# A change to a kernel

A Trainium2 kernel in raw Bass. Each change is traced through the code before it is run; then its result is given, and at the end why.

## The inputs

From the reference program:

~~~python
kernel_name = 'mk_decoder_preln_d4_seqx_r8_b6c9bd'
~~~

The reference program's inputs, by name, type and shape:

~~~text
x: float32 [16, 64, 256]
ctx_512: float32 [16, 64, 64]
L0_attn_Wq: float32 [192, 256]
L0_attn_Wk: float32 [192, 256]
L0_attn_Wv: float32 [384, 256]
L0_attn_Wb: float32 [6, 256]
L0_attn_Wa: float32 [6, 256]
L0_attn_A_log: float32 [6]
L0_attn_dt_bias: float32 [6]
L0_attn_conv_wq: float32 [192, 4]
L0_attn_conv_wk: float32 [192, 4]
L0_attn_conv_wv: float32 [384, 4]
L0_attn_Wg: float32 [384, 256]
L0_attn_norm_w: float32 [64]
L0_attn_Wo: float32 [256, 384]
L0_ffn_gate_w: float32 [256, 8]
L0_ffn_fc1_w: float32 [8, 256, 256]
L0_ffn_fc1_b: float32 [8, 256]
L0_ffn_fc2_w: float32 [8, 256, 256]
L0_ffn_fc2_b: float32 [8, 256]
L0_ffn_alpha: float32 [8]
L1_attn_Wa: float32 [64, 256]
L1_attn_ba: float32 [64]
L1_attn_Wb: float32 [64, 256]
L1_attn_bb: float32 [64]
L1_attn_Wout: float32 [256, 64]
L1_attn_bout: float32 [256]
L1_xattn_Wq: float32 [2048, 256]
L1_xattn_w_kc_q: float32 [16, 128, 192]
L1_xattn_w_kc_kv: float32 [16, 128, 64]
L1_xattn_W_qr: float32 [16, 192, 64]
L1_xattn_W_kr: float32 [16, 64, 64]
L1_xattn_Wo: float32 [256, 2048]
L1_ffn_Wg: float32 [8, 256, 256]
L1_ffn_Wu: float32 [8, 256, 256]
L1_ffn_Wd: float32 [8, 256, 256]
L1_ffn_Ga: float32 [2, 256, 64]
L1_ffn_Gb: float32 [2, 64, 256]
L1_ffn_Ua: float32 [2, 256, 64]
L1_ffn_Ub: float32 [2, 64, 256]
L1_ffn_Da: float32 [2, 256, 64]
L1_ffn_Db: float32 [2, 64, 256]
L1_ffn_Wr: float32 [256, 8]
L1_ffn_temperature: float32 [1]
L2_attn_Wq: float32 [16, 256, 16]
L2_attn_bq: float32 [16, 16]
L2_attn_Wk: float32 [16, 256, 16]
L2_attn_bk: float32 [16, 16]
L2_attn_Wv: float32 [16, 256, 16]
L2_attn_bv: float32 [16, 16]
L2_attn_Wo: float32 [256, 256]
L2_attn_bo: float32 [256]
L2_xattn_Wq: float32 [2048, 256]
L2_xattn_w_kc_q: float32 [16, 128, 192]
L2_xattn_w_kc_kv: float32 [16, 128, 64]
L2_xattn_W_qr: float32 [16, 192, 64]
L2_xattn_W_kr: float32 [16, 64, 64]
L2_xattn_Wo: float32 [256, 2048]
L2_ffn_weight: float32 [256, 256]
L2_ffn_scale: float32 [256]
L2_ffn_expert_masks: float32 [32, 256, 256]
L2_ffn_router_w: float32 [32, 256]
L3_attn_Wq_a: float32 [256, 192]
L3_attn_q_norm_w: float32 [192]
L3_attn_Wq_b: float32 [192, 3072]
L3_attn_Wk_rope: float32 [256, 64]
L3_attn_Wkv_a: float32 [256, 64]
L3_attn_kv_norm_w: float32 [64]
L3_attn_Wkv_b: float32 [64, 4096]
L3_attn_Wo: float32 [2048, 256]
L3_ffn_A: float32 [8, 64, 256]
L3_ffn_Bw: float32 [8, 256, 64]
L3_ffn_Wg: float32 [8, 256]
~~~

## The kernel

This version passes the check below. Parts that the changes do not touch are left out, as marked.

~~~python
from contextlib import ExitStack, contextmanager
import concourse.bass as bass
from concourse import mybir
P = 128
BATCH, SEQ, D = 16, 64, 256
TOK = BATCH * SEQ
NT = TOK // P
KC = D // P
BANK = 512
EPS_LN = 1e-5
ALU = mybir.AluOpType
ACT = mybir.ActivationFunctionType
AX = mybir.AxisListType
F32 = mybir.dt.float32
# ... lines 15 to 20 stand in the diff
    def __init__(self, tensor, cols):
        self.tensor, self.cols, self.at = tensor, cols, 0
    def take(self, *dims, rows=P, dt=F32):
        n = 1
        for d in dims:
            n *= d
        words = (n + 1) // 2 if dt == BF16 else n
        assert self.at + words <= self.cols, (self.at, words, self.cols)
        ap = self.tensor[0:rows, self.at:self.at + words]
        self.at += words
# ... lines 31 to 37 left out
    def clear(self):
        self.at = 0
class Named:
    pass
class Kit:
    @contextmanager
    def stage(self, *names):
        nc = self.nc
        self.serial += 1
        named = {n: nc.alloc_semaphore(f"{n}_{self.serial}") for n in names}
        if self.former:
            nc.clear_and_free_semaphores(self.former)
        self.former = list(named.values())
        with nc.Block() as block:
            yield block, named
class Chain:
    def __init__(self, eng, sem):
        self.eng, self.sem, self.n = eng, sem, 0
    def step(self, ins):
        self.n += 1
        ins.then_inc(self.sem, 1)
        self.eng.wait_ge(self.sem, self.n)
# ... lines 60 to 64 left out
def bc(ap, dim, n):
    lst = [list(p) for p in ap.ap]
    lst.insert(dim, [0, n])
    return bass.AP(tensor=ap.tensor, offset=ap.offset, ap=lst)
def constants(k):
    nc = k.nc
    causal = k.h.rearrange("p j d -> p (j d)")[:, 0:NT * SEQ]
    with k.stage("zeroed", "ident", "x_in", "causal_in", "halves") as (block, s):
        @block.sync
        def _(sp):
            sp.dma_start(k.x, k.dram["x"].rearrange("b t d -> (b t) d").rearrange("(j p) d -> p j d", p=P)).then_inc(s["x_in"], 16)
            sp.dma_start(causal, k.dram["const_causal"]).then_inc(s["causal_in"], 16)
            sp.dma_start(k.rev, k.dram["const_rev"]).then_inc(s["x_in"], 16)
            sp.wait_ge(s["x_in"], 32)
        @block.vector
        def _(dve):
            dve.wait_ge(s["causal_in"], 16)
            nc.vector.tensor_copy(k.causal, causal).then_inc(s["halves"], 1)
            dve.wait_ge(s["ident"], 1)
            nc.vector.tensor_copy(k.ident16, k.ident).then_inc(s["halves"], 1)
        @block.gpsimd
        def _(pool):
            nc.gpsimd.memset(k.ident, 0.0).then_inc(s["zeroed"], 1)
            pool.wait_ge(s["zeroed"], 1)
            nc.gpsimd.affine_select(out=k.ident, in_=k.ident, compare_op=ALU.not_equal, fill=1.0, base=0,
                                    pattern=[[-1, P]], channel_multiplier=1).then_inc(s["ident"], 1)
def layernorm(k, eps=EPS_LN):
    nc, x, h, hT, ps = k.nc, k.x, k.h, k.hT, k.ps
    stats, mv, std, rstd = k.nstats, k.nmv, k.nstd, k.nrstd
    with k.stage("stats", "aggr", "veps", "std", "rstd", "normed", "turned", "hT") as (block, s):
        @block.vector
        def _(dve):
# ... lines 97 to 106 left out
            for j in range(NT):
                nc.vector.tensor_scalar(h[:, j, :], x[:, j, :], mv[:, j, 0:1], rstd[:, j:j + 1],
                                        ALU.subtract, ALU.mult).then_inc(s["normed"], 1)
        @block.tensor
        def _(pe):
            for j in range(NT):
                pe.wait_ge(s["normed"], j + 1)
                for c in range(KC):
                    at = (j % 4) * P
                    last = nc.tensor.transpose(ps[:, (j // 4) * KC + c, at:at + P], h[:, j, c * P:(c + 1) * P], k.ident)
                last.then_inc(s["turned"], 1)
        @block.scalar
        def _(act):
            act.wait_ge(s["veps"], 1)
            nc.scalar.activation(std, std, ACT.Sqrt).then_inc(s["std"], 1)
            for half in range(2):
                act.wait_ge(s["turned"], 4 * half + 4)
                for c in range(KC):
                    nc.scalar.copy(hT[:, c, half * BANK:(half + 1) * BANK], ps[:, half * KC + c, :]).then_inc(s["hT"], 1)
NORM_SEMS = ("n_stats", "n_aggr", "n_veps", "n_std", "n_rstd", "n_normed", "n_turned", "n_hT")
def norm_front(k, s, dve, i):
    nc = k.nc
    for j in (2 * i, 2 * i + 1):
        nc.vector.bn_stats(k.nstats[:, j, :], k.x[:, j, :]).then_inc(s["n_stats"], 1)
    for j in (2 * i, 2 * i + 1):
        dve.wait_ge(s["n_stats"], j + 1)
        nc.vector.bn_aggr(k.nmv[:, j, :], k.nstats[:, j, :]).then_inc(s["n_aggr"], 1)
    dve.wait_ge(s["n_aggr"], 2 * i + 2)
    nc.vector.tensor_scalar(k.nstd[:, 2 * i:2 * i + 2], k.nmv[:, 2 * i:2 * i + 2, 1], EPS_LN, None, ALU.add).then_inc(s["n_veps"], 1)
def norm_back(k, s, dve, i):
    nc = k.nc
    dve.wait_ge(s["n_std"], i + 1)
    nc.vector.reciprocal(k.nrstd[:, 2 * i:2 * i + 2], k.nstd[:, 2 * i:2 * i + 2]).then_inc(s["n_rstd"], 1)
    dve.wait_ge(s["n_rstd"], i + 1)
    for j in (2 * i, 2 * i + 1):
        nc.vector.tensor_scalar(k.h[:, j, :], k.x[:, j, :], k.nmv[:, j, 0:1], k.nrstd[:, j:j + 1],
                                ALU.subtract, ALU.mult).then_inc(s["n_normed"], 1)
# ... lines 144 to 151 left out
    for jj in range(2):
# ... lines 153 to 180 left out
    return bass.AP(tensor=ap.tensor, offset=ap.offset, ap=[[0, n]] + [list(p) for p in ap.ap])
def stage_L1_attn(k, w):
    nc, ps = k.nc, k.ps
# ... lines 184 to 187 left out
    S = 64
# ... lines 189 to 207 left out
        def _(act):
            act.wait_ge(w.sem, w.loaded)
            for g, dst in enumerate((a, b)):
                act.wait_ge(s["proj"], g + 1)
                nc.scalar.activation(dst, ps[0:S, 2 * g:2 * g + 2, :].rearrange("p a b -> p (a b)"), ACT.Tanh,
                                     bias=w.bias[:, g:g + 1]).then_inc(s["tanh"], 1)
            norm_scalar_part(k, s, act, (0, 1))
        @block.gpsimd
        def _(pool):
            pool.wait_ge(w.sem, w.loaded)
            nc.gpsimd.tensor_tensor(k.h, k.h, bc(w.bout, 1, NT), ALU.add).then_inc(s["hb"], 1)
            pool.wait_ge(s["hb"], 1)
            nc.gpsimd.tensor_tensor(k.x, k.x, k.h, ALU.add).then_inc(s["xh"], 1)
# ... lines 221 to 238 left out
GQA_KV, GQA_G, GQA_D = 8, 4, 8
# ... lines 240 to 245 left out
    for row in range(4):
# ... lines 247 to 253 left out
def stage_gqa(k, w):
    nc, ps, x = k.nc, k.ps, k.x
# ... lines 256 to 259 left out
    pr = k.work.take(2, 16, SEQ)
    pT = k.work.take(2, 8, P)
    mx = k.work.take(2, 16)
# ... lines 263 to 265 left out
    scale = float(GQA_D) ** -0.5
# ... lines 267 to 269 left out
    with k.stage("hzero", "hd", "spread", "vzero", "vones", "vals", "scored", "maxed", "centred", "expd", "turned", "copied",
                 "pv", "rsum", "normed", "added", *NORM_SEMS) as (block, s):
        @block.tensor
        def _(pe):
# ... lines 274 to 283 left out
            def turn(u):
                pe.wait_ge(s["expd"], u + 1)
                if u >= 1:
                    pe.wait_ge(s["copied"], 2 * u)
                for n in range(8):
                    last = nc.tensor.transpose(ps[:, 4 + n // 4, (n % 4) * P:(n % 4 + 1) * P],
                                               pr[:, u % 2, 2 * n:2 * n + 2, :].rearrange("p a t -> p (a t)"), k.ident)
                last.then_inc(s["turned"], 1)
# ... lines 292 to 392 left out
                nc.vector.tensor_tensor(xv, xv, ob.rearrange("p (c f) -> p c f", c=2), ALU.add).then_inc(s["added"], 1)
# ... lines 394 to 419 left out
        self.pr = room.take(3, NT, SEQ)
        self.mx = room.take(2, NT)
# ... lines 422 to 425 left out
def attend(k, block, s, t, key_rows, q_of, q_hooks, scale, causal=None, turn_banks=(2, 3)):
    nc, ps, x = k.nc, k.ps, k.x
    @block.tensor
    def _(pe):
        def scores(h):
# ... lines 431 to 437 left out
            for b in range(BATCH):
                tok, at = b * SEQ, (b // 2) * SEQ
# ... lines 440 to 444 left out
        def turn(h):
            pe.wait_ge(s["probs"], h + 1)
            gap = 1 if turn_banks[0] == turn_banks[1] else 2
            if h >= gap:
                pe.wait_ge(s["copied"], h + 1 - gap)
            for jp in range(4):
                last = nc.tensor.transpose(ps[:, turn_banks[h % 2], jp * P:(jp + 1) * P],
                                           t.pr[:, h % 3, 2 * jp:2 * jp + 2, :].rearrange("p a t -> p (a t)"), k.ident)
            last.then_inc(s["turned"], 1)
# ... lines 454 to 516 left out
    def _(dve):
        def normalise(dve, g):
            pr = t.pr[:, g % 3, :, :]
# ... lines 520 to 526 left out
        for h in range(NH + 2):
# ... lines 528 to 534 left out
            pr = t.pr[:, g % 3, :, :]
            mx, sm, rs = t.mx[:, g % 2, :], t.sm[:, g % 2, :], t.rs[:, g % 2, :]
# ... lines 537 to 550 left out
            nc.vector.tensor_tensor(xv, xv, ps[:, (0, 1, 4, 5)[i], :], ALU.add).then_inc(s["added"], 1)
# ... lines 552 to 557 left out
    w.table = r.take(2, 2, SEQ, rows=96)
# ... lines 559 to 586 left out
def fold_cross(k, w, t, c1, nf, qf):
    nc, ps = k.nc, k.ps
# ... lines 589 to 592 left out
    with k.stage("vzero", "vals", "c1", "c1s", "c2", "c2s", "nf", "nfs", "pm", "pms", "qf", "qfs", "rope", "dup", "kkT", "kks") as (block, s):
# ... lines 594 to 659 left out
        def _(pool):
            nc.gpsimd.memset(t.kvt, 0.0).then_inc(s["vzero"], 1)
# ... lines 662 to 680 left out
        def _(dve):
# ... lines 682 to 695 left out
                nc.vector.tensor_copy(t.kvt[rows, :, jj, :], w.raw[rows, :, :]).then_inc(s["vals"], 1)
# ... lines 697 to 708 left out
            for jp in range(4):
                at = (jp % 2) * 256
                nc.vector.tensor_copy(kkv[:, jp], ps[:, 6 + jp // 2, at:at + 256].rearrange("p (b j t) -> p b j t", b=2, j=2)).then_inc(s["kks"], 1)
def stage_L1_xattn(k, w):
    nc, ps = k.nc, k.ps
# ... lines 714 to 723 left out
    k.work.at = mark
# ... lines 725 to 748 left out
    nc, ps = k.nc, k.ps
# ... lines 750 to 758 left out
    w.region.at = 2 * 2 * SEQ
# ... lines 760 to 811 left out
        def _(pool):
            for v in range(2 * NH):
                pool.wait_ge(s["cosed"], v + 1)
                pool.wait_ge(s["sined"], v + 1)
                nc.gpsimd.tensor_tensor(ro[:, v % 2, :, :], ro[:, v % 2, :, :], sn, ALU.add).then_inc(s["roped"], 1)
# ... lines 817 to 851 left out
def stage_L3_attn(k, w):
    nc, ps = k.nc, k.ps
# ... lines 854 to 869 left out
        def _(pe):
            pe.wait_ge(w.sem, w.loaded)
            for j in range(NT):
                for c in range(KC):
                    last = nc.tensor.matmul(ps[:, j, 0:384], k.hT[:, c, j * P:(j + 1) * P], w.all[:, c, :],
                                            start=c == 0, stop=c == KC - 1)
                last.then_inc(s["lat"], 1)
# ... lines 877 to 907 left out
    with k.stage("vzero", "t_qn", "t_km", "c_qn", "c_km", "c_lat", "t_kv", "nope", "noped", "pm", "pms", "kvs") as (block, s):
# ... lines 909 to 940 left out
        def _(pool):
            nc.gpsimd.memset(kvt, 0.0).then_inc(s["vzero"], 1)
        @block.scalar
        def _(act):
            for g in range(4):
                act.wait_ge(s["pm"], g + 1)
                nc.scalar.copy(pm[:, 2 * g:2 * g + 2, :].rearrange("p a d -> p (a d)"), ps[:, 7, :]).then_inc(s["pms"], 1)
        @block.vector
        def _(dve):
# ... lines 950 to 968 left out
            for jj in range(2):
                rows = slice(64 * jj, 64 * jj + 64)
                nc.vector.tensor_copy(kvt[rows, :, jj, :], ps[rows, 0, :].rearrange("p (n d) -> p n d", d=DH)).then_inc(s["kvs"], 1)
    w.region.at = w.mark
    t = Latent(w.region, k.work, kk, kvt, pm, Region(k.h.rearrange("p j d -> p (j d)"), NT * D))
    hi = slice(64, 128)
    with k.stage("q_top", "cosed", "sined", *CORE_SEMS) as (block, s):
# ... lines 976 to 987 left out
        def act_q(act, v):
# ... lines 989 to 992 left out
            nc.scalar.copy(qb[0:64, h % 3, (v % 2) * BANK:(v % 2 + 1) * BANK], ps[0:64, 0, :]).then_inc(s["q_top"], 1)
# ... lines 994 to 1006 left out
        def _(pool):
            for v in range(2 * NH):
                q = qb[hi, (v // 2) % 3, (v % 2) * BANK:(v % 2 + 1) * BANK]
                pool.wait_ge(s["q_top"], v + 1)
                pool.wait_ge(s["cosed"], v + 1)
                pool.wait_ge(s["sined"], v + 1)
                nc.gpsimd.tensor_tensor(q, q, sn[hi, :], ALU.add).then_inc(s["q_ready"], 1)
        attend(k, block, s, t, lambda h: (0, P), lambda h: qb[:, h % 3, :],
               {"pe": lambda pe, h: pe_q(pe, 2 * h), "pe_b": lambda pe, h: pe_q(pe, 2 * h + 1),
                "act": lambda act, h: act_q(act, 2 * h), "act_b": lambda act, h: act_q(act, 2 * h + 1),
                "dve": lambda dve, h: dve_q(dve, 2 * h), "dve_b": lambda dve, h: dve_q(dve, 2 * h + 1), "ready": lambda h: 2 * h + 2}, 192 ** -0.5, causal=k.causal)
# ... lines 1018 to 1031 stand in the diff
    chain.step(nc.vector.tensor_reduce(mx, logits, AX.X, ALU.max))
    nc.vector.tensor_tensor(pr, logits, bc(mx, 2, E), ALU.subtract).then_inc(s["shifted"], 1)
    dve.wait_ge(s["exps"], 1)
    chain.step(nc.vector.tensor_reduce(sm, pr, AX.X, ALU.add))
    chain.step(nc.vector.reciprocal(sm, sm))
    chain.step(nc.vector.tensor_tensor(pr, pr, bc(sm, 2, E), ALU.mult))
def route_logits(k, pe, w_router, E, bank, sem):
    for j in range(NT):
        for c in range(KC):
            last = k.nc.tensor.matmul(k.ps[:, bank, j * E:(j + 1) * E], k.hT[:, c, j * P:(j + 1) * P],
# ... lines 1042 to 1056 left out
def stage_L0_ffn(k, w):
    nc, ps, x, E = k.nc, k.ps, k.x, 8
    k.work.clear()
    r = k.work
    pr, sel, sel2, rest, comb = (r.take(NT, E) for _ in range(5))
    f = First(r, E)
    mx, sm = r.take(NT), r.take(NT)
    act1 = r.take(2, KC, TOK)
    combT = r.take(TOK, rows=E)
    h_top, h_rest = k.rounded.take(KC, TOK, dt=F32R), k.rounded.take(KC, TOK, dt=F32R)
    w_top, w_rest = k.rounded.take(2, KC, P, dt=F32R), k.rounded.take(2, KC, P, dt=F32R)
    half_weights = lambda q: w.fc1[:, q // 2, :, (q % 2) * P:(q % 2 + 1) * P]
    with k.stage("h_top", "h_rest", "w_top", "w_rest", "logits", "shifted", "exps", "chain", "comb", "combT", "cT", "h1", "gelu", "y", "acc", "bias", "biased",
# ... lines 1070 to 1073 left out
        def _(pe):
            pe.wait_ge(w.sem, w.loaded)
            route_logits(k, pe, w.gate, E, 7, s["logits"])
            for e in range(E + 1):
                if e < E:
                    for m in range(2):
                        q = 2 * e + m
                        pe.wait_ge(s["w_rest"], q + 1)
                        if e == 0:
                            pe.wait_ge(s["h_rest"], KC)
# ... lines 1084 to 1105 left out
                if e >= 1:
                    pe.wait_ge(s["gelu"], 4 * e)
                    for i in range(4):
                        if e >= 2:
                            pe.wait_ge(s["acc"], 8 * (e - 2) + 2 * i + 2)
# ... lines 1111 to 1121 left out
        def _(pool):
            for q in range(2 * E):
                pool.wait_ge(s["w_top"], q + 1)
                nc.gpsimd.tensor_tensor(w_rest[:, q % 2], half_weights(q), w_top[:, q % 2], ALU.subtract).then_inc(s["w_rest"], 1)
        def round_weights(act, q):
            nc.scalar.copy(w_top[:, q % 2], half_weights(q)).then_inc(s["w_top"], 1)
        @block.scalar
        def _(act):
            for c in range(KC):
                nc.scalar.copy(h_top[:, c, :], k.hT[:, c, :]).then_inc(s["h_top"], 1)
            act.wait_ge(w.sem, w.loaded)
            round_weights(act, 0)
            round_weights(act, 1)
            act.wait_ge(s["shifted"], 1)
# ... lines 1136 to 1152 left out
                nc.vector.tensor_tensor(h_rest[:, c, :], k.hT[:, c, :], h_top[:, c, :], ALU.subtract).then_inc(s["h_rest"], 1)
# ... lines 1154 to 1200 left out
def stage_L1_ffn(k, w):
    import math
    nc, ps, x, E = k.nc, k.ps, k.x, 8
# ... lines 1204 to 1206 left out
    z, dist, fb, sel, sel2, zone, wt = (r.take(NT, E) for _ in range(7))
# ... lines 1208 to 1211 left out
    h_top, h_rest = k.rounded.take(KC, TOK, dt=F32R), k.rounded.take(KC, TOK, dt=F32R)
    w_top, w_rest = k.rounded.take(2, 2, KC, P, dt=F32R), k.rounded.take(2, 2, KC, P, dt=F32R)
    half_weights = lambda q: [t[:, q // 2, :, (q % 2) * P:(q % 2 + 1) * P] for t in (w.g, w.u)]
    with k.stage("h_top", "h_rest", "w_top", "w_rest", "low", "lowed", "logits", "z", "sig", "dist", "expd", "chain", "gu", "silu", "mid", "y", "acc",
# ... lines 1216 to 1258 left out
        def _(pool):
            for q in range(2 * E):
                pool.wait_ge(s["w_top"], 2 * q + 2)
                for i, t in enumerate(half_weights(q)):
                    nc.gpsimd.tensor_tensor(w_rest[:, q % 2, i], t, w_top[:, q % 2, i], ALU.subtract).then_inc(s["w_rest"], 1)
        def round_weights(act, q):
            for i, t in enumerate(half_weights(q)):
                nc.scalar.copy(w_top[:, q % 2, i], t).then_inc(s["w_top"], 1)
        @block.scalar
        def _(act):
            for c in range(KC):
                nc.scalar.copy(h_top[:, c, :], k.hT[:, c, :]).then_inc(s["h_top"], 1)
            act.wait_ge(w.sem, w.loaded)
# ... lines 1272 to 1276 left out
            nc.scalar.activation(wt, dist, ACT.Exp, scale=-1.0 / 0.1).then_inc(s["expd"], 1)
            nc.scalar.activation(fb, dist, ACT.Exp, scale=-1.0 / 0.3).then_inc(s["expd"], 1)
# ... lines 1279 to 1287 left out
        def _(dve):
            chain = Chain(dve, s["chain"])
            for c in range(KC):
                dve.wait_ge(s["h_top"], c + 1)
                nc.vector.tensor_tensor(h_rest[:, c, :], k.hT[:, c, :], h_top[:, c, :], ALU.subtract).then_inc(s["h_rest"], 1)
            dve.wait_ge(w.sem, w.loaded)
            dve.wait_ge(s["logits"], 1)
# ... lines 1295 to 1334 left out
            def accumulate(e):
                for j in range(NT):
                    if j % 2 == 0:
                        dve.wait_ge(s["y"], 4 * e + j // 2 + 1)
                    if e:
                        dve.wait_ge(s["acc"], 8 * (e - 1) + j + 1)
                    nc.vector.scalar_tensor_tensor(x[:, j, :], ps[:, 4 + j // 2, (j % 2) * D:(j % 2 + 1) * D], wt[:, j, e:e + 1], x[:, j, :],
                                                   ALU.mult, ALU.add).then_inc(s["acc"], 1)
                    if e == E - 1 and j % 2:
                        dve.wait_ge(s["acc"], 8 * e + j + 1)
                        norm_front(k, s, dve, j // 2)
                        if j > 1:
                            norm_back(k, s, dve, j // 2 - 1)
# ... lines 1348 to 1352 left out
            norm_back(k, s, dve, NT // 2 - 1)
def load_L2_ffn(k, w, sem):
    d, eng, r = k.dram, k.nc.sync, w.region
    w.mask = r.take(32, KC, D)
    w.wT, w.router, w.scale = k.fixed.take(KC, D), k.fixed.take(KC, 32), k.fixed.take(D)
    p = "L2_ffn_"
    eng.dma_start(w.wT, d[p + "weightT"].rearrange("(c p) o -> p c o", p=P)).then_inc(sem, 16)
    eng.dma_start(w.router, d[p + "routerT"].rearrange("(c p) e -> p c e", p=P)).then_inc(sem, 16)
    eng.dma_start(w.scale, row_on_all(d[p + "scale"])).then_inc(sem, 16)
# ... lines 1362 to 1462 stand in the diff
    w.a, w.b, w.router = r.take(KC, BANK), r.take(4, D), r.take(KC, 8)
    p = "L3_ffn_"
    eng.dma_start(w.a, d[p + "AT"].rearrange("(c p) r -> p c r", p=P)).then_inc(sem, 16)
    eng.dma_start(w.b, d[p + "BT"].rearrange("(q p) o -> p q o", p=P)).then_inc(sem, 16)
    eng.dma_start(w.router, d[p + "WgT"].rearrange("(c p) e -> p c e", p=P)).then_inc(sem, 16)
    return 48
def stage_L3_ffn(k, w):
    nc, ps, x, E, R = k.nc, k.ps, k.x, 8, 64
# ... lines 1471 to 1473 left out
    pr, sel = r.take(NT, E), r.take(NT, E)
    f = First(r, E)
    mx, sm = r.take(NT), r.take(NT)
    low, lowT = r.take(2, BANK), r.take(2, BANK)
    with k.stage("logits", "shifted", "exps", "chain", "low", "kept", "turned", "copied", "y", "added") as (block, s):
        @block.tensor
        def _(pe):
            pe.wait_ge(w.sem, w.loaded)
            route_logits(k, pe, w.router, E, 7, s["logits"])
            for i in range(NT + 2):
                if i < NT:
                    if i >= 2:
                        pe.wait_ge(s["kept"], i - 1)
                    for c in range(KC):
                        last = nc.tensor.matmul(ps[:, i % 2, :], k.hT[:, c, i * P:(i + 1) * P], w.a[:, c, :], start=c == 0, stop=c == KC - 1)
                    last.then_inc(s["low"], 1)
                if 1 <= i <= NT:
                    j = i - 1
                    pe.wait_ge(s["kept"], j + 1)
# ... lines 1493 to 1497 left out
                if i >= 2:
                    j = i - 2
                    pe.wait_ge(s["copied"], j + 1)
                    if j >= 2:
                        pe.wait_ge(s["added"], j - 1)
# ... lines 1503 to 1506 left out
        def _(act):
            act.wait_ge(s["shifted"], 1)
            nc.scalar.activation(pr, pr, ACT.Exp).then_inc(s["exps"], 1)
            for j in range(NT):
                act.wait_ge(s["turned"], j + 1)
                if j >= 2:
                    act.wait_ge(s["y"], j - 1)
                nc.scalar.copy(lowT[:, j % 2, :], ps[:, 2 + j % 2, :]).then_inc(s["copied"], 1)
        @block.vector
        def _(dve):
            chain = Chain(dve, s["chain"])
            dve.wait_ge(s["logits"], 1)
# ... lines 1519 to 1522 left out
            for j in range(NT + 2):
                if j < NT:
# ... lines 1525 to 1527 left out
                    nc.vector.tensor_tensor(low[:, j % 2, :].rearrange("p (e r) -> p e r", r=R),
                                            ps[:, j % 2, :].rearrange("p (e r) -> p e r", r=R), bc(sel[:, j, :], 2, R), ALU.mult).then_inc(s["kept"], 1)
                if j >= 2:
                    dve.wait_ge(s["y"], j - 1)
                    nc.vector.tensor_tensor(x[:, j - 2, :], x[:, j - 2, :], ps[:, 4 + j % 2, 0:D], ALU.add).then_inc(s["added"], 1)
# ... lines 1533 to 1544 left out
def stage_L2_attn(k, w):
    nc, ps, x = k.nc, k.ps, k.x
# ... lines 1547 to 1551 left out
    yT = k.work.take(KC, TOK)
    pr, pT = k.work.take(2, 16, SEQ), k.work.take(2, NT, P)
    mx, sm, rs = k.work.take(2, 16), k.work.take(2, 16), k.work.take(2, 16)
    with k.stage("bk", "qk", "copied", "xb") as (block, s):
        @block.tensor
        def _(pe):
            pe.wait_ge(w.sem, w.loaded)
            for i, t in enumerate((w.q, w.k)):
                for m in range(2):
                    for half in range(2):
                        for c in range(KC):
                            last = nc.tensor.matmul(ps[:, 4 * i + 2 * m + half, :], t[:, c, m * P:(m + 1) * P],
                                                    k.hT[:, c, half * BANK:(half + 1) * BANK], start=c == 0, stop=c == KC - 1)
                    last.then_inc(s["qk"], 1)
        @block.gpsimd
        def _(pool):
            pool.wait_ge(w.sem, w.loaded)
            nc.gpsimd.tensor_tensor(x, x, bc(w.bo, 1, NT), ALU.add).then_inc(s["xb"], 1)
        @block.vector
        def _(dve):
            dve.wait_ge(w.sem, w.loaded)
            for g in range(2):
                nc.vector.tensor_scalar(bk[:, g, :], w.bias[:, 1, :], w.pmask[:, g:g + 1], None, ALU.mult).then_inc(s["bk"], 1)
            for m in range(2):
                dve.wait_ge(s["qk"], m + 1)
                nc.vector.tensor_scalar(qT[:, m, :], ps[:, 2 * m:2 * m + 2, :].rearrange("p a b -> p (a b)"), w.bias[:, 0, m:m + 1], None,
                                        ALU.add).then_inc(s["copied"], 1)
        @block.scalar
        def _(act):
            act.wait_ge(w.sem, w.loaded)
            act.wait_ge(s["bk"], 2)
            for m in range(2):
                act.wait_ge(s["qk"], m + 3)
# ... lines 1585 to 1592 stand in the diff
                for g in range(2):
                    for c in range(KC):
                        last = nc.tensor.matmul(ps[64 * g:64 * g + 64, b // 4, (b % 4) * P:(b % 4 + 1) * P],
                                                k.hT[:, c, b * SEQ:(b + 1) * SEQ], w.v[:, c, g * P:(g + 1) * P],
                                                start=c == 0, stop=c == KC - 1, tile_position=(0, 64 * g))
                if b % 4 == 3:
                    last.then_inc(s["v"], 1)
            def scores(u):
                c, i = divmod(u, 4)
                at = 6 * (u % 2)
                if u == 0:
                    pe.wait_ge(s["vals"], 4)
                elif u >= 2:
                    pe.wait_ge(s["centred"], u - 1)
                rows = slice(32 * i, 32 * i + 32)
                for bank in range(2):
                    nc.tensor.matmul(ps[:, at + bank, :], k.ident16, k.causal, start=True, stop=False, skip_group_check=True)
                for b in range(BATCH):
                    j = b // 2
                    last = nc.tensor.matmul(ps[64 * (b % 2):64 * (b % 2) + 64, at + j // 4, (j % 4) * P:(j % 4 + 1) * P],
# ... lines 1613 to 1615 left out
            def turn(u):
                pe.wait_ge(s["probs"], u + 1)
                if u:
                    pe.wait_ge(s["copied"], 2 * u)
                for j in range(NT):
                    last = nc.tensor.transpose(ps[:, 2 + j // 4, (j % 4) * P:(j % 4 + 1) * P],
                                               pr[:, u % 2, 2 * j:2 * j + 2, :].rearrange("p a t -> p (a t)"), k.ident)
                last.then_inc(s["turned"], 1)
            def weigh(u):
                c, i = divmod(u, 4)
                pe.wait_ge(s["copied"], 2 * u + 2)
                if c:
                    pe.wait_ge(s["yT"], 1)
# ... lines 1629 to 1634 left out
            for u in range(8 + 3):
                if u < 8:
                    scores(u)
                if 2 <= u < 10:
                    turn(u - 2)
                if u >= 3:
                    weigh(u - 3)
            pe.wait_ge(s["yT"], KC)
            pe.wait_ge(s["centred"], 8)
            pe.wait_ge(s["copied"], 16)
            for j in range(NT):
                for c in range(KC):
                    last = nc.tensor.matmul(ps[:, j // 2, (j % 2) * D:(j % 2 + 1) * D], yT[:, c, j * P:(j + 1) * P], w.o[:, c, :],
                                            start=c == 0, stop=c == KC - 1)
                if j % 2:
                    last.then_inc(s["out"], 1)
            for i in range(NT // 2):
                norm_turn(k, s, pe, i, (4, 5))
# ... lines 1653 to 1658 stand in the diff
                act.wait_ge(s["pv"], u - 1)
            for n in range(2):
                nc.scalar.copy(pT[:, u % 2, 4 * n:4 * n + 4, :].rearrange("p a b -> p (a b)"), ps[:, 2 + n, :]).then_inc(s["copied"], 1)
        def copy_out(act, c):
            act.wait_ge(s["pv"], 4 * c + 4)
            nc.scalar.activation(yT[:, c, :], ps[:, 4:6, :].rearrange("p a b -> p (a b)"), ACT.Identity,
                                 bias=w.bias[:, 2, c:c + 1]).then_inc(s["yT"], 1)
        @block.scalar
        def _(act):
            for u in range(8):
                act.wait_ge(s["centred"], u + 1)
                nc.scalar.activation(pr[:, u % 2, :, :], pr[:, u % 2, :, :], ACT.Exp, scale=0.25).then_inc(s["expd"], 1)
# ... lines 1671 to 1679 left out
        def _(dve):
            dve.wait_ge(s["vzero"], 1)
            for n in range(4):
                dve.wait_ge(s["v"], n + 1)
                for g in range(2):
                    rows = slice(64 * g, 64 * g + 64)
                    ins = nc.vector.tensor_copy(vblk[rows, 4 * n:4 * n + 4, :, g, :],
                                                ps[rows, n, :].rearrange("p (b h d) -> p b h d", b=4, d=16))
                ins.then_inc(s["vals"], 1)
            def centre(u):
                sc = ps[:, 6 * (u % 2):6 * (u % 2) + 2, :].rearrange("p a (h t) -> p (a h) t", t=SEQ)
                dve.wait_ge(s["scored"], u + 1)
                nc.vector.tensor_reduce(mx[:, u % 2, :], sc, AX.X, ALU.max).then_inc(s["maxed"], 1)
# ... lines 1693 to 1695 left out
                nc.vector.tensor_tensor(pr[:, u % 2, :, :], sc, bc(mx[:, u % 2, :], 2, SEQ), ALU.subtract).then_inc(s["centred"], 1)
            def normalise(u):
                p, a, b = pr[:, u % 2, :, :], sm[:, u % 2, :], rs[:, u % 2, :]
                dve.wait_ge(s["expd"], u + 1)
                nc.vector.tensor_reduce(a, p, AX.X, ALU.add).then_inc(s["summed"], 1)
# ... lines 1701 to 1709 left out
            for i in range(4):
                dve.wait_ge(s["out"], i + 1)
                xv = x[:, 2 * i:2 * i + 2, :].rearrange("p a b -> p (a b)")
                nc.vector.tensor_tensor(xv, xv, ps[:, i, :], ALU.add).then_inc(s["added"], 1)
                dve.wait_ge(s["added"], i + 1)
# ... lines 1715 to 1748 left out
def stage_L0_attn(k, w):
    nc, ps, x = k.nc, k.ps, k.x
# ... lines 1751 to 1835 left out
        def _(pool):
            nc.gpsimd.tensor_tensor(gate.rearrange("p j (h d) -> p (j h) d", d=DV0), gate.rearrange("p j (h d) -> p (j h) d", d=DV0),
                                    bc(w.norm, 1, NT * NH0), ALU.mult).then_inc(s["wn"], 1)
# ... lines 1839 to 1883 left out
    k.work.at, r.at = mark
# ... lines 1885 to 1899 left out
    flat = lambda t: t.rearrange("p a b -> p (a b)")
# ... lines 1901 to 1903 left out
    with k.stage(*names) as (block, s):
# ... lines 1905 to 1913 left out
        def _(pe):
# ... lines 1915 to 1937 left out
            def turn(h):
                pe.wait_ge(s["R1"], h + 1)
                for j in range(NT):
                    for half, own in enumerate(halves):
                        last = nc.tensor.matmul(ps[own, front_banks(h)[1], j * SEQ:(j + 1) * SEQ], Rm[h % 4][own, j, :],
                                                k.ident[own, own], start=True, stop=True, tile_position=(SEQ * half, SEQ * half))
                last.then_inc(s["turned"], 1)
# ... lines 1945 to 2058 left out
        def _(act):
            def exps(h):
# ... lines 2061 to 2114 left out
                nc.vector.tensor_tensor(flat(Rm[h % 4]), flat(Rm[h % 4]), ps[:, 3 * (h % 2) + 2, :], ALU.subtract).then_inc(s["R"], 1)
# ... lines 2116 to 2148 left out
    r.at = mark[1]
    k.work.at = mark[0] + NT * 384
# ... lines 2151 to 2153 left out
    with k.stage("sq", "ss", "eps", "std", "rstd", "on", "og", "turned", "copied", "y", "added",
                 *NORM_SEMS) as (block, s):
        @block.scalar
        def _(act):
# ... lines 2158 to 2160 left out
            for j in range(NT):
                act.wait_ge(s["turned"], j + 1)
                nc.scalar.copy(oT[:, j, :, :].rearrange("p a b -> p (a b)"), ps[:, j % 4, 0:384]).then_inc(s["copied"], 1)
# ... lines 2164 to 2169 left out
        def add(dve, j):
            dve.wait_ge(s["y"], j + 1)
            nc.vector.tensor_tensor(x[:, j, :], x[:, j, :], ps[:, 4 + j % 4, 0:D], ALU.add).then_inc(s["added"], 1)
        def layernorm_pair(dve, i):
            dve.wait_ge(s["added"], 2 * i + 2)
# ... lines 2175 to 2177 left out
        def _(dve):
            dve.wait_ge(s["sq"], 1)
            nc.vector.tensor_reduce(ss.rearrange("p j h -> p (j h)"), sq.rearrange("p j (h d) -> p (j h) d", d=DV0), AX.X, ALU.add).then_inc(s["ss"], 1)
# ... lines 2181 to 2198 left out
        def _(pe):
            for j in range(NT + 1):
                if j < NT:
# ... lines 2202 to 2204 left out
                    for c in range(3):
                        last = nc.tensor.transpose(ps[:, j % 4, c * P:(c + 1) * P], o_tm[:, j, c * P:(c + 1) * P], k.ident)
                    last.then_inc(s["turned"], 1)
                if j >= 1:
                    i = j - 1
                    pe.wait_ge(s["copied"], i + 1)
                    if i >= 4:
                        pe.wait_ge(s["added"], i - 3)
# ... lines 2213 to 2219 left out
SUBLAYERS = [
    (load_L0_attn, stage_L0_attn), (load_gqa, stage_gqa), (load_L0_ffn, stage_L0_ffn),
    (load_L1_attn, stage_L1_attn),
    (lambda k, w, sem: load_latent_cross(k, w, sem, "L1_xattn_"), stage_L1_xattn), (load_L1_ffn, stage_L1_ffn),
# ... lines 2224 to 2230 stand in the diff
        k.nc, k.dram, k.serial, k.former = nc, dram, 0, []
        total, fixed_cols = 53200, 7904
        arena = ctx.enter_context(nc.sbuf_tensor("fixed", [P, fixed_cols], F32))
        wreg = [ctx.enter_context(nc.sbuf_tensor(f"weights{i}", [P, W_COLS], F32)) for i in range(2)]
        work_cols = total - fixed_cols - 2 * W_COLS
        k.ps = ctx.enter_context(nc.psum_tensor("ps", [P, 8, BANK], F32))
# ... lines 2237 to 2240 left out
        k.hT = fixed.take(KC, TOK)
        k.ident = fixed.take(P)
        k.ident16 = fixed.take(P, dt=BF16)
        k.rev = fixed.take(32)
# ... lines 2245 to 2250 stand in the diff
        def start_loads(n):
            if n < len(STAGES):
                w = Named()
                w.region = Region(wreg[n % 2], W_COLS)
                w.sem = nc.alloc_semaphore(f"weights_of_{STAGES[n]}")
                w.loaded = SUBLAYERS[STAGES[n]][0](k, w, w.sem)
                loads[n] = w
        start_loads(0)
        for n, layer in enumerate(STAGES):
            start_loads(n + 1)
            rounded = ROUNDED_COLS.get(layer, 0)
            with ExitStack() as room:
                k.work = Region(room.enter_context(nc.sbuf_tensor(f"work_{n}", [P, work_cols - rounded], F32)), work_cols - rounded)
                if rounded:
                    k.rounded = Region(room.enter_context(nc.sbuf_tensor(f"rounded_{n}", [P, rounded], F32R)), rounded)
# ... lines 2266 to 2268 left out
        with nc.Block() as block:
            @block.sync
            def _(sp):
                sp.dma_start(out.rearrange("b t d -> (b t) d").rearrange("(j p) d -> p j d", p=P), k.x).then_inc(stored, 16)
                sp.wait_ge(stored, 16)
def lay_out(inputs):
# ... lines 2275 to 2278 left out
    o["ctxK"] = i["ctx_512"].reshape(TOK, 64).T.reshape(2, 2, 2, 8, NT, 2, SEQ).transpose(5, 2, 3, 0, 1, 4, 6).reshape(4, 8, 4, NT * SEQ)
# ... lines 2280 to 2366 left out
~~~

## The check

Each version is built for the chip and then run in the instruction-level simulator with its race detector on. The run must end, and the outputs must be finite and agree with the reference within bounds. A version can fail by a data race, a semaphore race, a deadlock, NaN or inf, wrong values, a read of memory that it has not written, or a refusal by the build. The simulator fills memory that was never written with NaN and refuses most reads of bytes that still belong to an earlier tile.

## Change 1, to the kernel above

~~~diff
--- before.py
+++ after.py
@@ -15,6 +15,7 @@
 BF16 = mybir.dt.bfloat16
 F32R = mybir.dt.float32r
 U32 = mybir.dt.uint32
+I32 = mybir.dt.int32
 W_COLS = 16384
 STAGES = list(range(12))
 class Region:
@@ -1018,14 +1019,17 @@
 class First:
     def __init__(self, room, E):
         self.mx, self.eq, self.mr = room.take(NT), room.take(NT, E), room.take(NT)
-def pick_first(k, chain, vals, f, sel):
+def pick_first(k, chain, vals, f, sel, picked=None):
     nc = k.nc
     E = vals.shape[-1]
     chain.step(nc.vector.tensor_reduce(f.mx, vals, AX.X, ALU.max))
     chain.step(nc.vector.tensor_tensor(f.eq, vals, bc(f.mx, 2, E), ALU.is_equal))
     chain.step(nc.vector.tensor_tensor(f.eq, f.eq, bc(k.rev[:, 0:E], 1, NT), ALU.mult))
     chain.step(nc.vector.tensor_reduce(f.mr, f.eq, AX.X, ALU.max))
-    chain.step(nc.vector.tensor_tensor(sel, f.eq, bc(f.mr, 2, E), ALU.is_equal))
+    if picked is None:
+        chain.step(nc.vector.tensor_tensor(sel, f.eq, bc(f.mr, 2, E), ALU.is_equal))
+    else:
+        nc.vector.tensor_tensor(sel, f.eq, bc(f.mr, 2, E), ALU.is_equal).then_inc(picked, 1)
 def softmax_rows(k, dve, chain, s, logits, pr, mx, sm):
     nc = k.nc
     E = pr.shape[-1]
@@ -1362,101 +1366,174 @@
     for e in range(32):
         eng.dma_start(w.mask[:, e], d[p + "masksT"][e].rearrange("(c p) o -> p c o", p=P)).then_inc(sem, 16)
     return 16 * 35
+BLOCKS = (TOK - 32) // P + 32
 def stage_L2_ffn(k, w):
-    nc, ps, x, E = k.nc, k.ps, k.x, 32
+    nc, ps, x, h, E = k.nc, k.ps, k.x, k.h, 32
     MAGIC = 1.5 * 2 ** 23
+    GROUP, LOADS, STORES, TURNED = 3, 4, 3, 3
+    groups = BLOCKS // GROUP
+    assert groups * GROUP == BLOCKS
     k.work.clear()
     r = k.work
-    pr, sel = r.take(NT, E), r.take(NT, E)
+    pr, sel = r.take(NT, E), r.take(NT, E, dt=BF16)
     f = First(r, E)
     mx, sm = r.take(NT), r.take(NT)
-    acc = k.h
-    h_top, h_rest = k.rounded.take(KC, TOK, dt=F32R), k.rounded.take(KC, TOK, dt=F32R)
-    w_top, w_rest = k.rounded.take(2, KC, D, dt=F32R), k.rounded.take(2, KC, D, dt=F32R)
-    with k.stage("logits", "shifted", "exps", "chain", "ternary", "masked", "h_top", "h_rest", "w_top", "w_rest", "y", "acc", "zero", "scaled", "added",
-                 *NORM_SEMS) as (block, s):
+    before, every = r.take(P, dt=BF16), r.take(P, dt=BF16)
+    step, number = r.take(NT), r.take(BLOCKS)
+    above, place = r.take(E, NT), r.take(NT, E)
+    count, nblk, ends, base, one = (r.take(E) for _ in range(5))
+    spot = r.take(NT, dt=U32)
+    past, passed = r.take(BLOCKS, E), r.take(BLOCKS)
+    table = r.take(BLOCKS, dt=I32)
+    slots, sortedT = r.take(LOADS, GROUP, D), r.take(TURNED, KC, P)
+    ys, back = r.take(STORES, GROUP, D), r.take(NT, D)
+    flat = w.mask.rearrange("p e c o -> p (e c o)")
+    by_group = lambda t: t.rearrange("(g n p) d -> g p n d", n=GROUP, p=P)
+    sorted_in, sorted_out = by_group(k.sorted_in), by_group(k.sorted_out)
+    POOL_MASKS = 6
+    with k.stage("logits", "shifted", "exps", "chain", "ternary", "masked", "masked_p", "order", "sel", "ranks", "spots", "table",
+                 "sent", "slots0", "slots1", "slots2", "slots3", "sorted", "sortedT", "y", "ys", "kept0", "kept1", "kept2",
+                 *(f"back{j}" for j in range(NT)), "added", *NORM_SEMS) as (block, s):
+        loaded = lambda g: (s[f"slots{g % LOADS}"], 16 * (g // LOADS + 1))
+        kept = lambda g: (s[f"kept{g % STORES}"], 16 * (g // STORES + 1))
         @block.tensor
         def _(pe):
+            def turn(b):
+                g, n = divmod(b, GROUP)
+                if n == 0:
+                    pe.wait_ge(*loaded(g))
+                if b >= 4:
+                    pe.wait_ge(s["sortedT"], b - 3)
+                for c in range(KC):
+                    last = nc.tensor.transpose(ps[:, b % 4, c * P:(c + 1) * P], slots[:, g % LOADS, n, c * P:(c + 1) * P], k.ident)
+                last.then_inc(s["sorted"], 1)
+            def apply(b):
+                at = nc.tensor.value_load(table[0:1, b:b + 1], min_val=0, max_val=(E - 1) * KC * D)
+                pe.wait_ge(s["sortedT"], b + 1)
+                if b >= 4:
+                    pe.wait_ge(s["ys"], b - 3)
+                for c in range(KC):
+                    last = nc.tensor.matmul(ps[:, 4 + b % 4, 0:D], sortedT[:, b % TURNED, c, :], flat[:, bass.ds(at + c * D, D)],
+                                            start=c == 0, stop=c == KC - 1)
+                last.then_inc(s["y"], 1)
             pe.wait_ge(w.sem, w.loaded)
             route_logits(k, pe, w.router, E, 7, s["logits"])
-            pe.wait_ge(s["shifted"], 1)
-            pe.wait_ge(s["h_rest"], KC)
-            for e in range(E):
-                pe.wait_ge(s["w_rest"], e + 1)
-                for i in range(4):
-                    n = 4 * e + i
-                    if n >= 8:
-                        pe.wait_ge(s["acc"], 2 * (n - 8) + 2)
-                    for jj in range(2):
-                        j = 2 * i + jj
-                        for c in range(KC):
-                            for part, (a, b) in enumerate(((h_top, w_top), (h_top, w_rest), (h_rest, w_top))):
-                                last = nc.tensor.matmul(ps[:, n % 8, jj * D:(jj + 1) * D], a[:, c, j * P:(j + 1) * P],
-                                                        b[:, e % 2, c, :], start=c == 0 and part == 0, stop=c == KC - 1 and part == 2)
-                    last.then_inc(s["y"], 1)
-            pe.wait_ge(s["acc"], 8 * (E - 1))
+            pe.wait_ge(s["order"], 2)
+            pe.wait_ge(s["sel"], 1)
+            nc.tensor.matmul(ps[:, 5, 0:NT * E], every, sel.rearrange("p j e -> p (j e)"), start=True, stop=True)
+            nc.tensor.matmul(ps[:, 6, 0:NT * E], before, sel.rearrange("p j e -> p (j e)"), start=True, stop=False)
+            for j in range(NT - 1):
+                last = nc.tensor.matmul(ps[:, 6, (j + 1) * E:NT * E].rearrange("p (j e) -> p j e", e=E), every,
+                                        bc(sel[:, j, :], 1, NT - 1 - j), start=False, stop=j == NT - 2)
+            last.then_inc(s["ranks"], 1)
+            turn(0)
+            turn(1)
+            pe.wait_ge(s["table"], 1)
+            pe.wait_ge(s["masked"], E - POOL_MASKS)
+            pe.wait_ge(s["masked_p"], POOL_MASKS)
+            for b in range(BLOCKS):
+                if b + 2 < BLOCKS:
+                    turn(b + 2)
+                apply(b)
             for i in range(NT // 2):
                 norm_turn(k, s, pe, i, (0, 1))
         @block.scalar
         def _(act):
-            for c in range(KC):
-                nc.scalar.copy(h_top[:, c, :], k.hT[:, c, :]).then_inc(s["h_top"], 1)
-            for e in range(E):
-                act.wait_ge(s["masked"], e + 1)
-                if e >= 2:
-                    act.wait_ge(s["y"], 4 * e - 4)
-                nc.scalar.copy(w_top[:, e % 2], w.mask[:, e]).then_inc(s["w_top"], 1)
-                if e == 0:
-                    act.wait_ge(s["shifted"], 1)
-                    nc.scalar.activation(pr, pr, ACT.Exp).then_inc(s["exps"], 1)
+            act.wait_ge(s["shifted"], 1)
+            nc.scalar.activation(pr, pr, ACT.Exp).then_inc(s["exps"], 1)
+            for b in range(BLOCKS):
+                act.wait_ge(s["sorted"], b + 1)
+                if b >= TURNED:
+                    act.wait_ge(s["y"], b - TURNED + 1)
+                nc.scalar.copy(sortedT[:, b % TURNED].rearrange("p c t -> p (c t)"), ps[:, b % 4, 0:KC * P]).then_inc(s["sortedT"], 1)
             norm_scalar_part(k, s, act, (0, 1))
+        @block.sync
+        def _(sp):
+            def load(g):
+                sem, _ = loaded(g)
+                if g >= LOADS:
+                    sp.wait_ge(s["sorted"], GROUP * (g - LOADS + 1))
+                sp.dma_start(slots[:, g % LOADS], sorted_in[g]).then_inc(sem, 16)
+            def store(g):
+                sem, _ = kept(g)
+                sp.wait_ge(s["ys"], GROUP * (g + 1))
+                sp.dma_start(sorted_out[g], ys[:, g % STORES]).then_inc(sem, 16)
+            sp.wait_ge(s["sent"], 16 * NT)
+            for g in range(LOADS):
+                load(g)
+            for g in range(groups):
+                if g + LOADS < groups:
+                    load(g + LOADS)
+                store(g)
         @block.gpsimd
         def _(pool):
-            nc.gpsimd.memset(acc, 0.0).then_inc(s["zero"], 1)
+            nc.gpsimd.memset(before, 1.0).then_inc(s["order"], 1)
+            nc.gpsimd.memset(every, 1.0).then_inc(s["order"], 1)
+            pool.wait_ge(s["order"], 2)
+            nc.gpsimd.affine_select(out=before, in_=before, compare_op=ALU.is_gt, fill=0.0, base=0,
+                                    pattern=[[1, P]], channel_multiplier=-1).then_inc(s["order"], 1)
             pool.wait_ge(s["ternary"], 1)
-            for e in range(E):
-                nc.gpsimd.tensor_tensor(w.mask[:, e], w.mask[:, e], w.wT, ALU.mult).then_inc(s["masked"], 1)
+            for e in range(E - POOL_MASKS, E):
+                nc.gpsimd.tensor_tensor(w.mask[:, e], w.mask[:, e], w.wT, ALU.mult).then_inc(s["masked_p"], 1)
+            pool.wait_ge(s["spots"], 1)
+            for j in range(NT):
+                nc.gpsimd.indirect_dma_start(k.sorted_in, bass.IndirectOffsetOnAxis(spot[:, j:j + 1], 0),
+                                             h[:, j, :], None).then_inc(s["sent"], 16)
+            for g in range(groups - STORES, groups):
+                pool.wait_ge(*kept(g))
+            for j in range(NT):
+                nc.gpsimd.indirect_dma_start(back[:, j, :], None, k.sorted_out,
+                                             bass.IndirectOffsetOnAxis(spot[:, j:j + 1], 0)).then_inc(s[f"back{j}"], 16)
         @block.vector
         def _(dve):
             chain = Chain(dve, s["chain"])
+            nc.vector.memset(one, 1.0).then_inc(s["chain"], 1)
+            chain.n += 1
+            chain.step(nc.vector.tensor_scalar(step, k.rev[:, 0:NT], -float(P), 32.0 * P, ALU.mult, ALU.add))
+            for at in range(0, BLOCKS, 32):
+                n = min(32, BLOCKS - at)
+                chain.step(nc.vector.tensor_scalar(number[:, at:at + n], k.rev[:, 0:n], -1.0, 32.0 + at, ALU.mult, ALU.add))
             dve.wait_ge(w.sem, w.loaded)
             chain.step(nc.vector.tensor_scalar(w.wT, w.wT, 2.0, 1.0, ALU.mult, ALU.min))
             chain.step(nc.vector.tensor_scalar(w.wT, w.wT, -1.0, MAGIC, ALU.max, ALU.add))
-            nc.vector.tensor_scalar(w.wT, w.wT, MAGIC, None, ALU.subtract).then_inc(s["ternary"], 1)
-            for c in range(KC):
-                dve.wait_ge(s["h_top"], c + 1)
-                nc.vector.tensor_tensor(h_rest[:, c, :], k.hT[:, c, :], h_top[:, c, :], ALU.subtract).then_inc(s["h_rest"], 1)
-            def rest(e):
-                dve.wait_ge(s["w_top"], e + 1)
-                nc.vector.tensor_tensor(w_rest[:, e % 2], w.mask[:, e], w_top[:, e % 2], ALU.subtract).then_inc(s["w_rest"], 1)
-            rest(0)
+            chain.step(nc.vector.tensor_scalar(w.wT, w.wT, MAGIC, None, ALU.subtract))
+            nc.vector.tensor_tensor(w.wT, w.wT, bc(w.scale, 1, KC), ALU.mult).then_inc(s["ternary"], 1)
             dve.wait_ge(s["logits"], 1)
             softmax_rows(k, dve, chain, s, ps[:, 7, 0:NT * E].rearrange("p (j e) -> p j e", e=E), pr, mx, sm)
-            pick_first(k, chain, pr, f, sel)
-            chain.step(nc.vector.tensor_tensor(sel, sel, bc(f.mx, 2, E), ALU.mult))
-            dve.wait_ge(s["zero"], 1)
-            for e in range(E):
-                if e + 1 < E:
-                    rest(e + 1)
-                for j in range(NT):
-                    n = 4 * e + j // 2
-                    if j % 2 == 0:
-                        dve.wait_ge(s["y"], n + 1)
-                    if e:
-                        dve.wait_ge(s["acc"], 8 * (e - 1) + j + 1)
-                    nc.vector.scalar_tensor_tensor(acc[:, j, :], ps[:, n % 8, (j % 2) * D:(j % 2 + 1) * D], sel[:, j, e:e + 1],
-                                                   acc[:, j, :], ALU.mult, ALU.add).then_inc(s["acc"], 1)
-                    if e == E - 1 and j % 2:
-                        i = j // 2
-                        pair = slice(2 * i, 2 * i + 2)
-                        dve.wait_ge(s["acc"], 8 * e + j + 1)
-                        nc.vector.tensor_tensor(acc[:, pair, :], acc[:, pair, :], bc(w.scale, 1, 2), ALU.mult).then_inc(s["scaled"], 1)
-                        dve.wait_ge(s["scaled"], i + 1)
-                        nc.vector.tensor_tensor(x[:, pair, :], x[:, pair, :], acc[:, pair, :], ALU.add).then_inc(s["added"], 1)
-                        dve.wait_ge(s["added"], i + 1)
-                        norm_front(k, s, dve, i)
-                        if i:
-                            norm_back(k, s, dve, i - 1)
+            pick_first(k, chain, pr, f, sel, s["sel"])
+            dve.wait_ge(s["ranks"], 1)
+            chain.step(nc.vector.tensor_reduce(count, ps[:, 5, 0:NT * E].rearrange("p (j e) -> p e j", e=E), AX.X, ALU.add))
+            chain.step(nc.vector.tensor_tensor(above, bc(count, 2, NT), bc(step, 1, E), ALU.is_gt))
+            chain.step(nc.vector.tensor_reduce(nblk, above, AX.X, ALU.add))
+            chain.step(nc.vector.tensor_tensor_scan(ends, one, nblk, 0.0, ALU.mult, ALU.add))
+            chain.step(nc.vector.tensor_tensor(base, ends, nblk, ALU.subtract))
+            chain.step(nc.vector.scalar_tensor_tensor(place, bc(base, 1, NT), float(P), ps[:, 6, 0:NT * E].rearrange("p (j e) -> p j e", e=E),
+                                                      ALU.mult, ALU.add))
+            chain.step(nc.vector.tensor_tensor(place, place, sel, ALU.mult))
+            chain.step(nc.vector.tensor_reduce(mx, place, AX.X, ALU.add))
+            nc.vector.tensor_copy(spot, mx).then_inc(s["spots"], 1)
+            row = slice(0, 1)
+            chain.step(nc.vector.tensor_tensor(past[row], bc(ends[row], 1, BLOCKS), bc(number[row], 2, E), ALU.is_le))
+            chain.step(nc.vector.tensor_reduce(passed[row], past[row], AX.X, ALU.add))
+            nc.vector.tensor_scalar(table[row], passed[row], E - 1.0, float(KC * D), ALU.min, ALU.mult).then_inc(s["table"], 1)
+            dve.wait_ge(s["ternary"], 1)
+            for e in range(E - POOL_MASKS):
+                nc.vector.tensor_tensor(w.mask[:, e], w.mask[:, e], w.wT, ALU.mult).then_inc(s["masked"], 1)
+            for b in range(BLOCKS):
+                g, n = divmod(b, GROUP)
+                dve.wait_ge(s["y"], b + 1)
+                if n == 0 and g >= STORES:
+                    dve.wait_ge(*kept(g - STORES))
+                nc.vector.tensor_copy(ys[:, g % STORES, n, :], ps[:, 4 + b % 4, 0:D]).then_inc(s["ys"], 1)
+            for j in range(NT):
+                dve.wait_ge(s[f"back{j}"], 16)
+                nc.vector.scalar_tensor_tensor(x[:, j, :], back[:, j, :], f.mx[:, j:j + 1], x[:, j, :], ALU.mult, ALU.add).then_inc(s["added"], 1)
+                if j % 2:
+                    i = j // 2
+                    dve.wait_ge(s["added"], j + 1)
+                    norm_front(k, s, dve, i)
+                    if i:
+                        norm_back(k, s, dve, i - 1)
             norm_back(k, s, dve, NT // 2 - 1)
 def load_L3_ffn(k, w, sem):
     d, eng, r = k.dram, k.nc.sync, w.region
@@ -1585,8 +1662,14 @@
                 for g in range(2):
                     nc.scalar.activation(kexp[:, m, g, :], ps[:, 4 + 2 * m:6 + 2 * m, :].rearrange("p a b -> p (a b)"), ACT.Identity,
                                          bias=bk[:, g, m:m + 1], scale=w.pmask[:, g:g + 1]).then_inc(s["copied"], 1)
+    blank = k.work.take(D)
     with k.stage("v", "vzero", "vals", "scored", "maxed", "centred", "expd", "summed", "recip", "probs", "turned", "copied", "pv",
-                 "yT", "out", "added", *NORM_SEMS) as (block, s):
+                 "yT", "out", "added", "blank", "cleared", *NORM_SEMS) as (block, s):
+        @block.sync
+        def _(sp):
+            sp.wait_ge(s["blank"], 1)
+            sp.dma_start(k.sorted_in.rearrange("(b p) d -> p b d", p=P), bc(blank, 1, BLOCKS)).then_inc(s["cleared"], 16)
+            sp.wait_ge(s["cleared"], 16)
         @block.tensor
         def _(pe):
             for b in range(BATCH):
@@ -1653,6 +1736,7 @@
         @block.gpsimd
         def _(pool):
             nc.gpsimd.memset(vblk, 0.0).then_inc(s["vzero"], 1)
+            nc.gpsimd.memset(blank, 0.0).then_inc(s["blank"], 1)
         def copy_turned(act, u):
             act.wait_ge(s["turned"], u + 1)
             if u >= 2:
@@ -2224,7 +2308,7 @@
     (load_L2_attn, stage_L2_attn), (lambda k, w, sem: load_latent_cross(k, w, sem, "L2_xattn_"), stage_L2_xattn), (load_L2_ffn, stage_L2_ffn),
     (load_L3_attn, stage_L3_attn), (load_gqa, stage_gqa), (load_L3_ffn, stage_L3_ffn),
 ]
-ROUNDED_COLS = {2: 5120, 5: 6144, 8: 6144}
+ROUNDED_COLS = {2: 5120, 5: 6144}
 def decoder(nc, dram, out):
     with ExitStack() as ctx:
         k = Kit()
@@ -2245,6 +2329,7 @@
         k.causal = fixed.take(NT * SEQ, dt=BF16)
         k.nstats, k.nmv = fixed.take(NT, 6), fixed.take(NT, 2)
         k.nstd, k.nrstd = fixed.take(NT), fixed.take(NT)
+        k.sorted_in, k.sorted_out = (nc.dram_tensor(n, (BLOCKS * P, D), F32).ap() for n in ("sorted_in", "sorted_out"))
         stored = nc.alloc_semaphore("stored")
         constants(k)
         loads = {}
~~~

### Trace

1. Hunks in order.
   - Import: adds `I32`.
   - `pick_first`: gains `picked`; the last compare can then raise that semaphore in place of the chain.
   - `stage_L2_ffn`: dense passes over 32 experts become a sort of tokens through DRAM (`sorted_in`, `sorted_out`), 39 blocks, transposes in banks 0-3, products in banks 4-7, ranks in banks 5 and 6. It adds the semaphores `masked_p`, `order`, `sel`, `ranks`, `spots`, `table`, `sent`, `slots*`, `sorted`, `sortedT`, `ys`, `kept*`, `back*`.
   - `stage_L2_attn`: adds `blank`, a clearing DMA on sync into `sorted_in`, and a Pool memset.
   - `ROUNDED_COLS`: loses key 8.
   - `decoder`: creates the two DRAM tensors.

2. Sizes. `BLOCKS = (TOK - 32) // P + 32` is 992 // 128 + 32 = 39, and 39 = 13 * 3, so the assert holds. The sum of ceil(count/128) over 32 experts with 1024 tokens is at most 39. Work columns for stage 8: 256 + 128 + 272 + 16 + 128 + 47 + 512 + 160 + 8 + 1248 + 39 + 39 + 3072 + 768 + 2304 + 2048 = 11045. The limit is 53200 - 7904 - 32768 = 12528, now that nothing is subtracted for rounded. It fits.

3. `blank = k.work.take(D)` adds 256 columns to `stage_L2_attn`. The printed takes there are 2048 + 2048 + 2048 + 96 = 6240; where `qT`, `kexp` and `vblk` live is left out, so the total cannot be formed. Pool writes `blank` and raises `blank`; sync waits for 1, stores zeros into all 39 * 128 rows and waits `cleared` 16 before the block ends. The scatter is two stages later, so every row of `sorted_in` has a writer before its first read.

4. Does `pick_first` with `picked` lose an order? The compare raises `sel`. PE does `pe.wait_ge(s["sel"], 1)`, then the matmuls, then `ranks`. DVE reads `sel` again only after `dve.wait_ge(s["ranks"], 1)`, so its own write is ordered through PE. The gate value `f.mx` is not rewritten. Closed.

5. Constants of the sort on Pool and PE. Pool issues, in order:
   `nc.gpsimd.memset(before, 1.0).then_inc(s["order"], 1)` brings order to 1;
   `nc.gpsimd.memset(every, 1.0).then_inc(s["order"], 1)` brings order to 2;
   `pool.wait_ge(s["order"], 2)`;
   `affine_select(out=before, in_=before, ...).then_inc(s["order"], 1)` brings order to 3.
   PE does `pe.wait_ge(s["order"], 2)` and then reads `before` as the stationary operand of the bank 6 matmul. Value 2 is reached by the two memsets alone, before the affine select has even started. Which other wait could order the select before that matmul?

6. Candidates for that order, by semaphore.
   - `sel` comes from DVE. DVE's waits up to that point are its own chain, `w.sem`, `logits` from PE and `exps` from Scalar. None comes from Pool.
   - `w.sem` comes from the weight DMAs.
   - Pool's `masked_p` follows the select, but PE waits for it only after the `ranks` matmuls.
   - Pool's `spots` wait and `sent` come later still, and they depend on `ranks`.
   So nothing orders the select's write of `before` with PE's read. The overview in the Trainium skill states that the engines run in parallel and synchronize only through semaphores, and that unsynced access to the same memory is a hazard. In time the select probably ends first, since DVE has softmax work to do, but that is not an order. The read is unordered on every schedule. If it came early, the ranks would count all 128 tokens of a column instead of the earlier ones.

7. Rank arithmetic, given a finished `before`. The select keeps 1 where m - p > 0, so column m sums tokens p < m. The `every` matmuls add the counts of earlier j to later columns: j = 0 covers columns 32 to 255 and j = 6 covers 224 to 255 with `stop=True`. Bank 6 has one start over all 256 columns, so the later matmuls accumulate where bits are set, as the Trainium skill's PSUM page states. Whether a group check objects to the differing ranges is not shown.

8. Place and table. If `rev` is 32 - e, `step` is 128j and `number` is 0 to 38; `const_rev` itself is left out. `nblk` is ceil(count/128), the scan gives inclusive ends, and `base` is exclusive. `passed` counts ends <= b; an unused block gets 32, limited to 31. The largest offset is 31 * 512 = 15872, and 15872 + 256 + 256 = 16384, the length of `flat`. `table` is written before PE's `value_load` through the wait on `table`. Closed for bounds; how many registers 39 loads need is not shown.

9. PSUM reuse. `turn(4)` writes bank 0 and waits `sortedT` 1; `turn(38)` writes bank 2 and waits 35, the copy of block 34. `apply(1)` writes bank 5, last read by the `count` reduce; `apply(2)` writes bank 6, read by `place`. PE's `table` wait comes after both, since each is a chain step. Bank 7's reads end before `exps` lets DVE go on. `apply(38)` waits `ys` 35. No two engines meet in a bank.

10. DMA slots. Load 4 waits `sorted` 3, the transposes of group 0; load 12 waits 27. `sent` is awaited in full at 128, so sharing one semaphore is sound. The last three `kept` waits are groups 10, 11 and 12 at 64, 64 and 80, which cover all earlier stores on each semaphore. DVE waits for the store of group g - 3 before refilling that `ys` slot. Sync's load then store order cannot block: load(g + 4) needs only transposes of group g, which need products up to about 3g - 6 drained, whose stores were issued already.

11. Other moved reads. The scatter reads `k.h`, which `norm_back` of the preceding stage presumably filled; that stage's end is left out. The new `norm_back` writes `h` after `back*`, which follow `sent`. Masks 0-25 go to DVE and 26-31 to Pool, both after `ternary`, and PE waits for 26 and 6. Scale is folded into `w.wT` before `ternary`. These close.

12. Forecast. The one certain fault is PE's wait on `order`: it asks for 2 where the select that finishes `before` makes it 3, so the Pool write and the PE read of the same SBUF bytes are unordered whatever the timing, and the race detector should report it. The open points of space in the attention stage and register count would be build refusals, but no printed line shows one. A data race is expected first.

Verdict before the run: it fails with a data race (chance of passing: 5 in 100).

### Result

The version failed with a data race.

~~~text
RaceCondition: Single-core race (core 0)
READ(work_8) without proper synchronization with prior op WRITE(work_8) which is Pool instruction #167, but this READ is only synchronized with Pool instructions through #166.
Prior Instruction I-11776 :  PL TensorScalarAffineSelect wait:S[order_17]>=2 out=[dt.bfloat16@work_8_set+1344:[[25056, 128], [1, 128]]] in=[R[Pool_zero], dt.bfloat16@work_8_set+1344:[[25056, 128], [1, 128]]] base=0 pattern=[[1, 128]] channel_multiplier=-1 compare_op=AluOpType.is_gt fill_value=nan  update:S[order_17]++1
Current Instruction I-10530 :  PE Matmult out=[dt.float32@ps_set+3072:[[4096, 128], [1, 256]]] in=[dt.bfloat16@work_8_set+512:[[25056, 128], [1, 256]], dt.bfloat16@work_8_set+1344:[[25056, 128], [1, 128]]] start_tensor_calc=True stop_tensor_calc=False tile_size=(128, 128) tile_position=(0, 0) 
~~~

## Trying a fix

Steps 5 and 6 found this: Pool instruction #167 is the affine_select on `before`, the third increment of `order`, while PE's wait for 2 covers only #166, the memset of `every`. The bank 6 matmul, I-10530, needs order 3, supplied by PE's own wait.

~~~diff
--- before.py
+++ after.py
@@ -1419,5 +1419,5 @@
             pe.wait_ge(w.sem, w.loaded)
             route_logits(k, pe, w.router, E, 7, s["logits"])
-            pe.wait_ge(s["order"], 2)
+            pe.wait_ge(s["order"], 3)
             pe.wait_ge(s["sel"], 1)
             nc.tensor.matmul(ps[:, 5, 0:NT * E], every, sel.rearrange("p j e -> p (j e)"), start=True, stop=True)
~~~

The three increments of `order` all come from Pool and the third follows Pool's own wait for 2, so PE's wait for 3 is reachable and orders both constants before both rank matmuls. No space or semaphore is added. What remains is what this race hid: the accumulation over differing ranges in bank 6, the indirect DMAs through DRAM, and the left-out contents of `const_rev`. The printed waits around them close, so a pass is likelier than not. Chance of passing: 77 in 100.

The patched version passed the check.

The run confirms the cause, and that the space, the registers and the bank 6 accumulation satisfy this check; it did not run on a chip. The patch cures the fault: the wait now counts the select. The rank matmuls are not two, as "both rank matmuls" has it, but nine, one into bank 5 and eight into bank 6, and the wait stands before all of them. It gives up one overlap, since the bank 5 matmul, which reads `every` and not `before`, now also waits for the select. No other printed place needs mending.

## Why change 1 failed

What decides the case is that a wait for at least a count orders only the increments it needs. A value met by the two fills says nothing of a third write that raises the same semaphore later. The rule comes from the message and from the Trainium skill's overview of engines that synchronize only through semaphores. Nothing protected these lines before, since `before`, `every` and `order` are new.

A chip has the same hole. An early read would give tokens of one expert and one `j` the same spot.

The trace in hindsight. The forecast before the change ran was right, with the right cause: steps 5 and 6 decided it. Step 10's "products up to about 3g - 6 drained" is loose by one: the last transpose of group g follows `apply(3g - 1)`, which waits `ys` 3g - 4, so blocks through 3g - 5 are drained, and sync still cannot block. The totals 11045 and 12528 recount. The patched version differs by one digit, so its pass settles step 3's space, step 7's group check and step 8's register doubt for this check. Step 6's "probably ends first" and step 11's "presumably filled" were guesses, the latter on left-out lines.

To carry over. When an operand is filled by one instruction and then finished in place by another, check that the finishing write, not just the initial fills, is ordered before the read: either the reader's semaphore value needs that write's increment, or another wait, an explicit drain or a barrier orders it.
